# A change to a kernel

A Trainium2 kernel in raw Bass. Each change is traced through the code before it is run; then its result is given, and at the end why.

## The inputs

From the reference program:

~~~python
kernel_name = 'mk_gnn_resnorm_d2_gnn_r8_2a0757'
~~~

The reference program's inputs, by name, type and shape:

~~~text
x: float32 [12500, 128]
src: int32 [200000]
dst: int32 [200000]
edge_attr_128: float32 [200000, 128]
L0_gnn_W_l: float32 [128, 128]
L0_gnn_W_r: float32 [128, 128]
L0_gnn_att: float32 [4, 32]
L0_gnn_bias: float32 [128]
L0_gnn_ln_gamma: float32 [128]
L0_gnn_ln_beta: float32 [128]
L1_gnn_W1: float32 [128, 128]
L1_gnn_b1: float32 [128]
L1_gnn_W2: float32 [128, 128]
L1_gnn_b2: float32 [128]
~~~

## The kernel

This version passes the check below. Parts that the changes do not touch are left out, as marked.

~~~python
from contextlib import ExitStack
import concourse.bass as bass
from concourse import mybir
F32 = mybir.dt.float32
I32 = mybir.dt.int32
ALU = mybir.AluOpType
ACT = mybir.ActivationFunctionType
AX = mybir.AxisListType
P = 128
D = 128
H = 4
C = D // H
T = 8
# ... lines 14 to 16 left out
R = 5
HC = C + 1
WC = H * HC + H
NA = 48
DW = D + H
# ... lines 22 to 32 left out
class Group:
# ... lines 34 to 37 left out
    def times(self, a, b=0):
        return a * self.c + b if self.j is None else self.j * (self.u * a) + (a * self.c + b)
    def use(self, a, b, ring=U):
        at = a * (self.c // ring) + b
        return at if self.j is None else self.j * (a * (self.u // ring)) + at
    def at_least(self, n):
        return self.j is not None or self.c >= n
# ... lines 45 to 95 left out
def wait_alone(eng, waits, sem, value):
    eng.wait_ge(sem, value)
    eng.sem_inc(waits, 1)
class Chain:
# ... lines 100 to 103 left out
    def mark(self, ins):
        self.n += 1
        ins.then_inc(self.sem, 1)
    def link(self, ins):
        self.mark(ins)
        self.eng.wait_ge(self.sem, self.base + self.n)
def build(nc, a, out, edges, groups, blocks):
# ... lines 111 to 117 left out
    def tiles(g):
        return tiles_of_last if g.j is None and g.c == groups - 1 else T
    ctx = ExitStack()
    with ctx:
# ... lines 122 to 129 left out
        x1_table = nc.dram_tensor("x1_table", (nodes, D), F32, kind="Internal").ap()
        rows = [sb(f"rows{s}", [P, T, PITCH]) for s in range(U)]
        ident = sb("ident", [P, P])
        iota_i = sb("iota_i", [P, P], I32)
        node_row = sb("node_row", [P, P])
        ids_i = sb("ids_i", [P, blocks], I32)
        node_id = sb("node_id", [P, blocks])
        w_lr = sb("w_lr", [P, 2 * D + H])
        w1, w2 = sb("w1", [P, D]), sb("w2", [P, D])
        att = sb("att", [P, D])
        att_col = sb("att_col", [P, 1])
        att_heads = sb("att_heads", [P, NA])
        first_row = sb("first_row", [1, P])
        bias, gamma, beta, b2 = (sb(n, [P, D]) for n in ("bias", "gamma", "beta", "b2"))
        b1 = sb("b1", [P, 1])
        warm = sb("warm", [P, 1])
        one = sb("one", [P, 1])
        zero = sb("zero", [P, 1])
        eps = sb("eps", [P, 1])
        ends_i = sb("ends_i", [1, 2 * groups], I32)
        firsts = sb("firsts", [P, groups])
        first_f = sb("first_f", [1, groups])
        ones = sb("ones", [1, P])
        spans = sb("spans", [1, 2 * groups], I32)
        starts = sb("starts", [1, groups + EXTRA + 2], I32)
        spots = groups // U + LAST
        homes = sb("homes", [1, spots + 2], I32)
        xr = sb("xr", [P, blocks + 1, D])
        sums = sb("sums", [P, blocks, WC])
        e_self = sb("e_self", [P, blocks, H])
        src_idx = [sb(f"src_idx{s}", [P, T], I32) for s in range(U)]
        dst_near = [sb(f"dst_near{s}", [P, T + 2], I32) for s in range(U)]
        dst_row = [sb(f"dst_row{s}", [P, G + T], I32) for s in range(U)]
        xr_win = [sb(f"xr_win{s}", [P, D]) for s in range(U)]
        xr_more = sb("xr_more", [P, D])
        node_of = [sb(f"node_of{s}", [P, G]) for s in range(2)]
        edge_of = [sb(f"edge_of{s}", [P, T, P]) for s in range(2)]
        relu_h = [sb(f"relu_h{s}", [P, T, D]) for s in range(2)]
        prod = sb("prod", [P, T, D])
        wmsg = [sb(f"wmsg{s}", [P, T, WC]) for s in range(2)]
        win = sb("win", [P, WC])
        dst_big, dst_rel = [sb(f"dst_big{s}", [P, T + 2]) for s in range(2)], sb("dst_rel", [P, T])
        logits, fwd, run = (sb(n, [P, H * T]) for n in ("logits", "fwd", "run"))
        step_pen = sb("step_pen", [P, H * T + 1])
        pen_first, pen_last, is_last = ([sb(f"{n}{s}", [P, T]) for s in range(2)] for n in ("pen_first", "pen_last", "is_last"))
        row_pen = sb("row_pen", [H, 2, P])
        carry_f, carry_b = sb("carry_f", [H, P + 1]), sb("carry_b", [H, P + 1])
        from_f, from_b, top = sb("from_f", [P, H, T]), sb("from_b", [P, H, T]), sb("top", [P, H, T])
        shifted = sb("shifted", [P, H, T + 1])
        r_exp, first_node = sb("r_exp", [P, H]), sb("first_node", [P, U])
        last_node = sb("last_node", [P, U])
        carried = sb("carried", [1, WC])
        ph = [pb(f"ph{s}", [P, T, D]) for s in range(2)]
        pT1, pT2 = pb("pT1", [P, 512]), pb("pT2", [P, 512])
        pA = [pb(f"pA{s}", [P, 512]) for s in range(2)]
        def in_tiles(t, n=T):
            return t[:, 0:n * P].rearrange("n (t p) -> n p t", t=n)
        def by_head(t, n=T):
            return t[:, 0:H * n].rearrange("p (h t) -> p h t", h=H)
        node_more = prod[:, :, :].rearrange("p t d -> p (t d)")
        logit_all = pT2[:, 0:T * NA]
        products, logit = logit_all[:, 0:H * T], logits[:, :]
# ... lines 192 to 198 stand in the diff
        firsts_bank = pA[0][:, 0:groups]
        pool_waits, pe_waits, v_waits, sp_waits, act_waits = (
            nc.alloc_semaphore(n) for n in ("pool_waits", "pe_waits", "v_waits", "sp_waits", "act_waits"))
        sems = {}
        def S(name):
            if name not in sems:
                sems[name] = nc.alloc_semaphore(name)
            return sems[name]
        def end_phase(*kept):
            ending = [n for n in sems if n not in kept]
            nc.clear_and_free_semaphores([sems[n] for n in ending])
            nc.all_engine_barrier()
            for n in ending:
                del sems[n]
        x_pair = a["x"].rearrange("(q p b) d -> q p b d", b=2, p=P)
        xl_pair = xl_table.rearrange("(q p b) d -> q p b d", b=2, p=P)
        xl_again = xl_table[:, 0:D].rearrange("(q p b) d -> q p b d", b=2, p=P)
        x1_pair = x1_table.rearrange("(q p b) d -> q p b d", b=2, p=P)
        xr_rows = xr_table[0:nodes, :].rearrange("(q p b) d -> p q (b d)", b=2, p=P)
        sums_blocks = sums_table[0:nodes, :].rearrange("(j q p b) k -> j p q b k", q=UP, b=2, p=P)
        def slots(t, width=D):
            flat = t[:, 0:G].bitcast(F32) if t in dst_row else \
                t[:, :, :].rearrange("p t d -> p (t d)") if len(t.shape) == 3 else t[:, :]
            return [flat[:, k:k + 2 * width].rearrange("p (b d) -> p b d", b=2)
                    for k in range(0, G - 2 * width + 1, 2 * width)]
        row_slots = slots(rows[0]) + slots(rows[1]) + slots(rows[2]) + slots(rows[3])
        ring_x, ring_a = row_slots[0:2 * R], row_slots[2 * R:3 * R]
        ring_b = (slots(edge_of[0]) + slots(edge_of[1]))[0:R]
        ring_w = (slots(edge_of[0], DW) + slots(edge_of[1], DW))[0:R]
        ring_c = (slots(node_of[0]) + slots(node_of[1]))[0:R]
        ring_d = (slots(dst_row[0]) + slots(dst_row[1]))[0:R]
        ring_e = (slots(dst_row[2]) + slots(dst_row[3]))[0:R]
        def split(t):
            return t[:, :, :].rearrange("p (q b) k -> p q b k", b=2)
        xr_pair, e_self_pair, sums_pair = split(xr[:, 0:blocks, :]), split(e_self), split(sums)
        xr_of = xr[:, 0:blocks, :].rearrange("p (q b) d -> p q (b d)", b=2)
        def heads_of(t):
            return t.rearrange("p b (h c) -> p b h c", h=H)
        def two(t):
            return t[:, :].unsqueeze(1).to_broadcast([P, 2, D])
        with nc.Block() as block:
            @block.sync
            def _(sp):
                for t, n in ((w_lr[:, 0:D], "W_l"), (w_lr[:, DW:DW + D], "W_r")):
                    sp.dma_start(t, a[n]).then_inc(S("products_in"), 16)
                def load(q):
                    if q.at_least(2 * R):
                        sp.wait_ge(S("x_taken"), q.times(1, 1 - 2 * R))
                    s = q.c % (2 * R)
                    sp.dma_start(ring_x[s], x_pair[q.times(1)]).then_inc(S(f"x_in{s}"), 16)
                def store(q):
                    s = q.c % R
                    if q.j is None and q.c < AHEAD:
                        sp.dma_start(src_idx[q.c][:, :], bass.AP(a["src"].tensor, q.c * G, [[T, P], [1, T]]))\
                          .then_inc(S(f"src_in0{q.c}"), 16)
                    sp.wait_ge(S("xl_ready"), q.times(1, 1))
                    sp.dma_start(xl_pair[q.times(1)], ring_w[s]).then_inc(S(f"xl_out{s}"), 16)
                    if s == R - 1 and q.c % UP < R:
                        sp.wait_ge(S("xr_ready"), q.times(1, 1))
                        sp.dma_start(xr_rows[:, bass.ds(q.times(1, 1 - R), R), :], xr_of[:, bass.ds(q.times(1, 1 - R), R), :])\
                          .then_inc(S("xr_out"), 16)
                node_loop(sp, pairs, [(load, 0), (store, 7)])
            @block.gpsimd
            def _(pool):
# ... lines 263 to 288 left out
                pool.sem_inc(S("consts_made"), 1)
# ... lines 290 to 295 left out
            def _(pe):
                pe.wait_ge(S("ident_ready"), 1)
                def across(q):
                    pe.wait_ge(S(f"x_in{q.c % (2 * R)}"), q.use(16, 16, 2 * R))
                    if q.at_least(2):
                        pe.wait_ge(S("xT_ready"), q.times(1, -1))
                    for b in range(2):
                        ins = pe.transpose((pT1, pT2)[q.c % 2][:, b * P:(b + 1) * P], ring_x[q.c % (2 * R)][:, b, :],
                                           ident[:, :])
                    ins.then_inc(S("x_taken"), 1)
                def product(q):
                    pe.wait_ge(S("xT_ready"), q.times(1, 1))
                    if not q.at_least(1):
                        pe.wait_ge(S("products_in"), 32)
                        pe.wait_ge(S("linear_ready"), 1)
                    if q.at_least(2):
                        pe.wait_ge(S("xr_ready"), q.times(1, -1))
                        pe.wait_ge(S("self_added"), q.times(1, -1))
                    for b in range(2):
                        ins = pe.matmul(lr_bank[q.c % 2][:, b, 0:DW + D], ring_a[q.c % R][:, b, :], w_lr[:, :],
                                        start=True, stop=True)
                    ins.then_inc(S("lr_ready"), 1)
# ... lines 318 to 322 left out
            def _(act):
# ... lines 324 to 338 left out
                def copy_xT(q):
                    act.wait_ge(S("x_taken"), q.times(1, 1))
                    pT = (pT1, pT2)[q.c % 2]
                    act.activation(ring_a[q.c % R], pT[:, 0:2 * P].rearrange("p (b n) -> p b n", b=2), ACT.Copy)\
                       .then_inc(S("xT_ready"), 1)
                def copy_out(q):
                    s = q.c % R
                    act.wait_ge(S("lr_ready"), q.times(1, 1))
                    if q.at_least(R):
# ... lines 348 to 356 left out
            def _(v):
                done = 0
                def link(ins):
                    nonlocal done
                    done += 1
                    ins.then_inc(S("node_chain"), 1)
# ... lines 363 to 371 left out
                v.sem_inc(S("linear_ready"), 1)
# ... lines 373 to 422 left out
        flat_h = [t[:, :, :].rearrange("p t d -> p (t d)") for t in ph]
        sum_bank = [flat_h[1][:, 0:2 * D], flat_h[1][:, 0:2 * D], flat_h[0][:, 0:2 * D], pT1[:, 0:2 * D]]
        out_of_bank = [flat_h[1][:, 512:512 + 2 * D], flat_h[1][:, 512:512 + 2 * D], flat_h[0][:, 512:512 + 2 * D], pT2[:, 0:2 * D]]
# ... lines 426 to 433 left out
        def merge_phase(g):
            return 0 if not g.at_least(1) else (g.c - 1) % U + 1
        def merge_of(g):
            return Group(g.j, (g.c - 1) // U, 1)
# ... lines 438 to 451 left out
        def add_up(pe, bank, parts):
            for k, part in enumerate(parts):
                ins = pe.matmul(bank, ident[:, :], part, start=(k == 0), stop=(k == len(parts) - 1))
            return ins
# ... lines 456 to 465 left out
        def scaled(act, k, of, bank):
            st = piece(k, at_stat, 24).rearrange("p (b s) -> p b s", b=2)
            for b in range(2):
                ins = act.activation(in_two(of)[:, b, :], in_two(bank)[:, b, :], ACT.Identity,
                                     bias=st[:, b, 10:11], scale=st[:, b, 9:10])
            return ins
# ... lines 472 to 504 left out
        def stats_of(v, k, bank):
            st = piece(k, at_stat, 24).rearrange("p (b s) -> p b s", b=2)
            for b in range(2):
                ins = v.bn_stats(st[:, b, 0:6], in_two(bank)[:, b, :])
            return ins
        def variances(v, k0, k1, tag, n):
            wait_alone(v, v_waits, S(f"{tag}_stats"), n)
            for k in range(k0, k1):
                st = piece(k, at_stat, 24).rearrange("p (b s) -> p b s", b=2)
                for b in range(2):
                    ins = v.bn_aggr(st[:, b, 6:8], st[:, b, 0:6])
            ins.then_inc(S(f"{tag}_var"), 1)
# ... lines 517 to 547 left out
        with nc.Block() as block:
            @block.sync
            def _(sp):
# ... lines 551 to 555 left out
                def step(g, near):
                    if g.j is None and g.c >= groups:
                        return
                    if merge_phase(g) == 3:
                        m = merge_of(g)
                        sp.load([home], homes[0:1, bass.ds(m.times(1), 1)])
                        wait_alone(sp, sp_waits, S("e_out"), 16)
                        wait_alone(sp, sp_waits, S("m_residual"), m.times(1, 1))
# ... lines 564 to 566 left out
                    if g.at_least(1):
# ... lines 568 to 583 left out
                    if not g.at_least(1):
# ... lines 585 to 587 left out
                    if g.at_least(1) and not (g.j is None and g.c + AHEAD - 1 >= groups):
                        load_sources(sp, g + (AHEAD - 1))
                sweep(sp, groups, step, spans)
                last_homes = [sp.alloc_register(f"sp_home{k}") for k in range(LAST)]
                sp.load(last_homes, homes[0:1, spots - LAST:spots])
                for k in range(LAST):
                    load_rows(sp, last_homes[k], 1 + k, "last_rows_in")
                for s in range(BACK):
                    sp.wait_ge(S(f"rows_free0{s}"), groups // U + 1)
                    sp.dma_start(src_idx[s][:, :], bass.AP(a["src"].tensor, s * G, [[T, P], [1, T]]))\
                      .then_inc(S(f"src_in1{s}"), 16)
            @block.gpsimd
            def _(pool):
                tables_stored(pool, ("xl",))
                def gather(s, n):
                    for t in range(n):
                        pool.indirect_dma_start(rows[s][:, t, 0:DW], None, xl_table[:, :],
                                                bass.IndirectOffsetOnAxis(ap=src_idx[s][:, t:t + 1], axis=0))\
                            .then_inc(S(f"gathered0{s}"), 16)
                with pool.Fori(0, groups // U - 1) as j:
                    for s in range(U):
                        wait_alone(pool, pool_waits, S(f"src_in0{s}"), j * 16 + 16)
                        wait_alone(pool, pool_waits, S(f"rows_free0{s}"), j + 1)
                        gather(s, T)
                for s in range(U):
                    wait_alone(pool, pool_waits, S(f"src_in0{s}"), 16 * (groups // U))
                    wait_alone(pool, pool_waits, S(f"rows_free0{s}"), groups // U)
                    gather(s, tiles(Group(None, groups - U + s)))
            @block.tensor
            def _(pe):
                n, n_hide, n_in, n_sum, n_win = (pe.alloc_register(r) for r in
                                                 ("pe_n", "pe_n_hide", "pe_n_in", "pe_n_sum", "pe_n_win"))
                for r in (n_hide, n_in, n_sum, n_win):
                    pe.reg_mov(r, 0)
                count = lambda r: pe.snap(r, min_val=1, max_val=1 << 20)
                pe.sem_inc(S("xr_more_used"), 1)
                pe.sem_inc(S("node_more_used"), 1)
                pe.sem_inc(S("edge_more_used"), 1)
                pe.sem_inc(S("m_residual"), 1)
                def sources(g):
                    s, h = g.c % U, ph[0]
                    wait_alone(pe, pe_waits, S(f"gathered0{s}"), g.use(16 * T, 16 * tiles(g)))
                    if g.at_least(1):
                        pe.wait_ge(S("relu_ready"), g.times(2, 0))
                    for t in range(tiles(g)):
                        pe.matmul(h[:, t, :], rows[s][:, t, 0:D], ident[:, :], start=(t % 4 == 0), stop=False,
                                  is_transpose=True)
                def targets(g, span):
                    s, h = g.c % U, ph[0]
                    def product(xr_of, one_hot, stop):
                        by_tile = one_hot.rearrange("n (t p) -> n t p", t=T)
                        return [pe.matmul(h[:, k:min(k + 4, tiles(g)), :], xr_of[:, :], by_tile[:, k:min(k + 4, tiles(g)), :],
                                          start=False, stop=stop) for k in range(0, tiles(g), 4)]
                    def further():
                        pe.reg_add(n_hide, n_hide, 1)
                        pe.reg_add(n_in, n_in, 16)
                        wait_alone(pe, pe_waits, S("node_more_made"), count(n_hide))
                        pe.wait_ge(S("xr_more_in"), count(n_in))
                        product(xr_more, node_more, False)[-1].then_inc(S("xr_more_used"), 1)
                        wait_alone(pe, pe_waits, S("xr_more_used"), count(n_hide) + 1)
                        pe.sem_inc(S("node_more_used"), 1)
                    further_windows(pe, n, span, further)
                    pe.wait_ge(S(f"xr_in{s}"), g.use(16, 16))
# ... lines 651 to 665 stand in the diff
                    return pe.transpose(pens_across[:, P:2 * P], pen_last[g.c % 2][:, 0:1].to_broadcast([P, H]), ident[:, :])
                def sum_up(g, span):
                    w = wmsg[g.c % 2]
                    def visit(k):
                        pe.reg_add(n_win, n_win, 1)
                        for t in range(tiles(g)):
                            ins = pe.matmul(pA[k][:, 0:WC], edge_of[k][:, t, :], w[:, t, :],
                                            start=(t == 0), stop=(t == tiles(g) - 1))
                        return ins
                    def further():
                        pe.reg_add(n_sum, n_sum, 1)
                        wait_alone(pe, pe_waits, S("edge_more_made"), count(n_sum))
                        visit(1).then_inc(S("edge_more_used"), 1)
                        wait_alone(pe, pe_waits, S("edge_more_used"), count(n_sum) + 1)
                        pe.sem_inc(S("summed"), 1)
                        wait_alone(pe, pe_waits, S("win_ready"), count(n_win))
                    further_windows(pe, n, span, further)
                    pe.wait_ge(S("edge_of_made"), g.times(1, 1))
                    ins = visit(0)
                    if not (g.j is None and g.c + 2 >= groups):
                        ins = turn_pens(g + 2)
                    ins.then_inc(S("summed"), 1)
                def pick_last(g):
                    wait_alone(pe, pe_waits, S("win_ready"), count(n_win))
                    pe.matmul(pick, last_node[:, g.c % U:g.c % U + 1], win[:, :], start=True, stop=True)\
                      .then_inc(S("picked"), 1)
                def merge_combine(m, k):
                    pe.wait_ge(S("late_in"), 112)
                    pe.wait_ge(S("m_agg"), m.times(1, 1))
                    combine(pe, k).then_inc(S("m_added"), 1)
                def merge_residual(m, k):
                    pe.wait_ge(S("m_gamma"), m.times(1, 1))
                    residual(pe, k).then_inc(S("m_residual"), 1)
                for _ in range(24):
                    pe.matmul(pA[0][:, 0:P], ident[:, :], ident[:, :], start=True, stop=True)
                pe.matmul(pA[1][:, 256:512], ident[:, :], w_lr[:, 0:256], start=True, stop=True)
                def step(g, near):
                    more = not (g.j is None and g.c >= groups)
                    beyond = not (g.j is None and g.c + 1 >= groups)
                    if not g.at_least(1):
# ... lines 706 to 712 stand in the diff
                        pe.wait_ge(S("run_ready"), g.times(1, 1))
                        run_h = by_head(run, tiles(g))
                        pe.transpose(pT1[0:H, 0:P], run_h[:, :, tiles(g) - 1], ident[:, :])
                        pe.transpose(pT1[0:H, P:2 * P], run_h[:, :, 0], ident[:, :]).then_inc(S("ends_across"), 1)
                    if beyond:
                        targets(g + 1, near(g + 1))
                    if more:
                        wait_alone(pe, pe_waits, S("carry_ready"), g.times(1, 1))
                        pe.transpose(back[:, 0:H], carry_f[:, 0:P], ident[0:H, 0:H])
                        pe.transpose(back[:, H:2 * H], carry_b[:, 1:P + 1], ident[0:H, 0:H])\
# ... lines 723 to 732 stand in the diff
                        pick_last(g + -1)
                    if merge_phase(g) == 3:
                        merge_residual(merge_of(g), 0)
                sweep(pe, groups, step, spans)
            @block.scalar
            def _(act):
                n, n_win, n_out, node = (act.alloc_register(r) for r in ("act_n", "act_n_win", "act_n_out", "act_node"))
                act.reg_mov(n_win, 0)
                act.reg_mov(n_out, 0)
# ... lines 742 to 747 stand in the diff
                    act.dma_start(t[:, :], a[of]).then_inc(S("late_in"), 16)
                act.dma_start(b1[:, :], a["b1"].rearrange("(p o) -> p o", o=1)).then_inc(S("late_in"), 16)
                def merge_load(m):
                    wait_alone(act, act_waits, S("win_out"), count(n_out) + 16)
                    load_sums(act, home, 0, "m_sums_in")
                def next_home(m):
                    act.load([home], homes[0:1, bass.ds(m.times(1, 1), 1)])
                def merge_exp(m, k0, k1):
                    act.wait_ge(S("m_exp_in"), m.times(1, 1))
                    raise_pair(act, k0, k1).then_inc(S("m_exp"), 1)
                def merge_scale(m, k):
                    act.wait_ge(S("m_a_offset"), m.times(1, 1))
                    scaled(act, k, sum_bank[k], sum_bank[k]).then_inc(S("m_a_normed"), 1)
                def merge_out(m, k, start):
# ... lines 762 to 768 stand in the diff
                def store_pads():
                    for first, deep, parts in pads:
                        act.dma_start(bass.AP(sums_table.tensor, first * WC, [[deep * WC, parts], [WC, deep], [1, WC]]),
                                      win[0:parts, :].unsqueeze(1).to_broadcast([parts, deep, WC])).then_inc(S("sums_padded"), 16)
                def pads_stored():
                    act.wait_ge(S("sums_padded"), 16 * len(pads))
                    act.sem_inc(S("win_out"), 16)
                def store_e():
                    act.dma_start(e_table.rearrange("(q p b) h -> p q (b h)", p=P, b=2),
                                  e_self[:, :, :].rearrange("p (q b) h -> p q (b h)", b=2)).then_inc(S("e_out"), 16)
                def relu(g):
                    for half, k in enumerate(range(0, tiles(g), 4)):
                        to = min(k + 4, tiles(g))
                        act.wait_ge(S("h_ready"), g.times(2, half + 1))
                        act.activation(relu_h[0][:, k:to, :], ph[0][:, k:to, :], ACT.Relu, scale=1.0 - GAT_SLOPE)\
                           .then_inc(S("relu_ready"), 1)
                def take_pens():
                    act.activation(row_pen[:, :, :], pens_across.rearrange("h (k p) -> h k p", k=2), ACT.Copy)\
                       .then_inc(S("row_pen_made"), 1)
                def keep(g, span, between):
                    def visit(k):
                        act.reg_add(n_win, n_win, 1)
                        act.reg_add(n_out, n_out, 16)
                        act.wait_ge(S("summed"), count(n_win))
                        act.wait_ge(S("win_out"), count(n_out))
                        act.activation(win[:, :], pA[k][:, 0:WC], ACT.Copy).then_inc(S("win_ready"), 1)
                        if k == 0 and not (g.j is None and g.c + 2 >= groups):
                            take_pens()
                        if merge_phase(g + 1) == 1:
                            wait_alone(act, act_waits, S("m_sums_in"), merge_of(g + 1).times(16, 16))
                        act.wait_ge(S("win_ready"), count(n_win))
                        at = act.snap(node, min_val=0, max_val=nodes - 1)
                        act.dma_start(bass.AP(sums_table.tensor, at * WC, [[WC, P], [1, WC]]), win[:, :])\
                           .then_inc(S("win_out"), 16)
                    def further():
                        visit(1)
                        act.reg_add(node, node, P)
                    act.reg_mov(node, span[0])
                    further_windows(act, n, span, further)
                    between()
                    visit(0)
                def exponentials(g):
                    act.wait_ge(S("shifted_ready"), g.times(1, 1))
                    heads, exps = wmsg[g.c % 2][:, 0:tiles(g), 0:H * HC].rearrange("p t (h k) -> p t h k", k=HC), shifted[:, :, 0:tiles(g)]
                    act.activation(weights[:, :, 0:tiles(g)], exps, ACT.Exp)
                    act.activation(heads[:, :, :, C], exps.rearrange("p h t -> p t h"), ACT.Exp)
                    act.activation(r_exp[:, :], shifted[:, :, T], ACT.Exp).then_inc(S("weights_ready"), 1)
                def enlarge(g):
                    act.wait_ge(S(f"near_in0{g.c % U}"), g.use(16, 16))
                    n = tiles(g) + 2
                    act.activation(dst_big[g.c % 2][:, 0:n], dst_near[g.c % U][:, 0:n], ACT.Copy, scale=BIG).then_inc(S("big_made"), 1)
                def distance(g):
                    s = g.c % U
                    act.wait_ge(S(f"row_in0{s}"), g.use(16, 16))
                    act.wait_ge(S("first_made"), g.times(1, 1))
                    if g.at_least(2):
                        act.wait_ge(S("h_ready"), g.times(2, -2))
                    ids = dst_row[s][:, 1:1 + tiles(g) * P].rearrange("n (p t) -> n p t", t=tiles(g))
                    act.activation(in_tiles(node_of[g.c % 2], tiles(g)), ids, ACT.Abs, scale=-1.0, bias=first_node[:, s:s + 1])\
                       .then_inc(S("distance_made"), 1)
                def node_one_hot(g):
                    of = node_of[g.c % 2][:, 0:tiles(g) * P]
                    act.wait_ge(S("distance_made"), g.times(1, 1))
                    act.activation(of, of, ACT.Relu, scale=-1.0, bias=one[:, :]).then_inc(S("node_of_made"), 1)
                def step(g, near):
                    later = not (g.j is None and g.c + 2 >= groups)
                    if not g.at_least(1):
# ... lines 836 to 844 left out
                    if merge_phase(g) == 1:
                        merge_load(merge_of(g))
                    if merge_phase(g) == 3:
                        merge_scale(merge_of(g), 0)
# ... lines 849 to 852 left out
                    def exp_now():
                        if not (g.j is None and g.c >= groups):
                            exponentials(g)
                        if merge_phase(g) == 1:
                            merge_exp(merge_of(g), 0, 1)
                        if merge_phase(g) == 2:
                            guess(act, 0, 1, "m_a", merge_of(g).times(1, 1))
                        if merge_phase(g) == 4:
                            guess(act, 0, 1, "m_b", merge_of(g).times(1, 1))
                    if g.at_least(1):
# ... lines 863 to 873 left out
                    if merge_phase(g) == 4:
                        merge_out(merge_of(g), 0, home)
                        next_home(merge_of(g))
# ... lines 877 to 880 left out
                wait_alone(act, act_waits, S("win_out"), count(n_out))
# ... lines 882 to 884 left out
            def _(v):
# ... lines 886 to 890 left out
                for s in range(U):
                    v.sem_inc(S(f"rows_free0{s}"), 1)
                v.sem_inc(S("dst_taken0"), U)
                v.sem_inc(S("src_taken0"), U)
                soft = Chain(v, S("soft_chain"))
                v.tensor_copy(near_row, node_row[:, :]).then_inc(S("near_row_made"), 1)
                v.wait_ge(S("near_row_made"), 1)
                link = Chain(v, S("head_chain")).link
                def homes_of_merges():
# ... lines 900 to 910 left out
                    v.sem_inc(S("homes_made"), 1)
# ... lines 912 to 957 left out
                def maxima(g):
                    soft.at(g.times(SOFT_LINKS))
                    v.wait_ge(S("products_ready"), g.times(1, 1))
# ... lines 961 to 975 left out
                def carry(g):
                    if g.at_least(1):
# ... lines 978 to 992 left out
                def edge_one_hot(g, span):
# ... lines 994 to 997 left out
                    one_hot = lambda k: v.tensor_tensor(edge_of[k][:, 0:n_of, :], dst_rel[:, 0:n_of].unsqueeze(2).to_broadcast([P, n_of, P]),
                                                        near_row.unsqueeze(1).to_broadcast([P, n_of, P]), ALU.is_equal)
# ... lines 1000 to 1008 left out
                    one_hot(0).then_inc(S("edge_of_made"), 1)
                def shift(g):
                    w = wmsg[g.c % 2]
                    v.wait_ge(S("carry_back"), g.times(1, 1))
                    n = tiles(g)
                    top_n, from_fn, from_bn = top[:, :, 0:n], from_f[:, :, 0:n], from_b[:, :, 0:n]
                    v.tensor_tensor(from_fn, back[:, 0:H].unsqueeze(2).to_broadcast([P, H, n]),
                                    pen_first[g.c % 2][:, 0:n].unsqueeze(1).to_broadcast([P, H, n]), ALU.add)
                    soft.link(v.tensor_tensor(from_bn, back[:, H:2 * H].unsqueeze(2).to_broadcast([P, H, n]),
                                              pen_last[g.c % 2][:, 0:n].unsqueeze(1).to_broadcast([P, H, n]), ALU.add))
                    soft.link(v.tensor_tensor(top_n, from_fn, by_head(run, n), ALU.max))
                    soft.link(v.tensor_tensor(top_n, top_n, from_bn, ALU.max))
                    v.tensor_tensor(w[:, 0:n, H * HC:WC], top_n.rearrange("p h t -> p t h"),
                                    is_last[g.c % 2][:, 0:n].unsqueeze(2).to_broadcast([P, n, H]), ALU.mult)
                    v.tensor_tensor(shifted[:, :, T], from_f[:, :, 0], top[:, :, 0], ALU.subtract)
                    v.tensor_tensor(shifted[:, :, 0:n], by_head(logit, n), top_n, ALU.subtract)\
                     .then_inc(S("shifted_ready"), 1)
                    wait_alone(v, v_waits, S("shifted_ready"), g.times(1, 1))
                    assert soft.n == SOFT_LINKS
                merging = Chain(v, S("merge_chain"))
                def merge_in(m, k0, k1):
                    merging.at(m.times(7))
                    wait_alone(v, v_waits, S("m_rows_in"), m.times(48, 48))
                    v.wait_ge(S("m_sums_in"), m.times(16, 16 * (k1 - k0)))
                    weights_in(v, k0, k1, merging.link).then_inc(S("m_exp_in"), 1)
                def merge_weigh(m, k0, k1):
                    merging.at(m.times(7), 3)
                    v.wait_ge(S("m_exp"), m.times(1, 1))
                    weights_out(v, k0, k1, merging.link)
                    for k in range(k0, k1):
                        weighted(v, k).then_inc(S("m_agg"), 1)
                def merge_stats(m, k, tag):
                    if tag == "m_a":
                        v.wait_ge(S("m_added"), m.times(1, 1))
                    else:
                        v.wait_ge(S("m_residual"), m.times(1, 2))
                    statistics(v, k, sum_bank[k] if tag == "m_a" else out_of_bank[k], tag, m.times(1, 1))
                def merge_root(m, k0, k1, tag):
                    refine(v, k0, k1, tag, m.times(1, 1)).then_inc(S(f"{tag}_offset"), 1)
                def merge_gamma(m, k):
                    v.wait_ge(S("late_in"), 112)
                    v.wait_ge(S("m_a_normed"), m.times(1, 1))
                    by_gamma(v, k).then_inc(S("m_gamma"), 1)
                def clear_neighbours(m):
                    n = (blocks + 1) * P - m.c * clear if m.j is None else clear
                    v.tensor_copy(neigh_t[:, bass.ds(m.times(clear), min(n, clear))], zero[:, :].to_broadcast([P, min(n, clear)]))
                def step(g, near):
                    last = g + -1
                    more = not (g.j is None and g.c >= groups)
                    if not g.at_least(1):
                        prepare(g)
                        first_of(g)
                        homes_of_merges()
                        first_of(g + 1)
                        starts_of_steps()
                        further_one_hots(g, near(g))
                    if more:
                        maxima(g)
                    if not (g.j is None and g.c + 1 >= groups):
                        further_one_hots(g + 1, near(g + 1))
                    if g.at_least(1):
                        carry(last)
                    if more:
# ... lines 1072 to 1077 stand in the diff
                        prepare(g + 1)
                    if more:
                        shift(g)
                    phase, m = merge_phase(g), merge_of(g)
                    if phase == 1:
                        merge_in(m, 0, 1)
                    if phase == 2:
                        merge_stats(m, 0, "m_a")
                    if phase == 3:
                        merge_gamma(m, 0)
                        clear_neighbours(m)
                    if phase == 4:
                        merge_stats(m, 0, "m_b")
                    if more:
                        weigh(g)
                    if phase == 1:
                        merge_weigh(m, 0, 1)
                    if phase == 2:
                        merge_root(m, 0, 1, "m_a")
                    if phase == 4:
                        merge_root(m, 0, 1, "m_b")
                sweep(v, groups, step, spans)
                v.wait_ge(S("last_rows_in"), 48 * LAST)
                for f in range(LAST):
                    v.tensor_tensor(in_two(piece(1 + f, at_norm)), in_two(piece(1 + f, at_x)), two(bias), ALU.add)
                for f in range(LAST):
                    v.tensor_tensor(in_two(piece(1 + f, at_out)), in_two(piece(1 + f, at_x)), two(beta), ALU.add)
        end_phase("last_rows_in", "last_sums_in", "x1_out", *[f"src_in1{s}" for s in range(BACK)])
        def of_last(at):
            return msets[:, 1:1 + LAST, at:at + 2 * D]
        def last_pieces():
            return [(1 + f, b) for f in range(LAST) for b in range(2)]
        def stat_of(k, b):
            return piece(k, at_stat, 24).rearrange("p (b s) -> p b s", b=2)[:, b, :]
        def row_of(k, at, b):
            return in_two(piece(k, at))[:, b, :]
        with nc.Block() as block:
            @block.tensor
            def _(pe):
                def rest_products(start, n, n16):
                    wait_alone(pe, pe_waits, S("rest_agg"), n())
                    combine(pe, 0).then_inc(S("rest_added"), 1)
                    wait_alone(pe, pe_waits, S("rest_gamma"), n())
                    residual(pe, 0).then_inc(S("rest_residual"), 1)
                left_over(pe, "pe0l", rest_products, homes[:, spots:spots + 2], SPAN)
            @block.scalar
            def _(act):
                span = [act.alloc_register(f"act0l_{n}") for n in ("start", "count")]
                act.load(span, homes[:, spots:spots + 2])
                act.wait_ge(S("last_exp_in"), 1)
                raise_pair(act, 1, 1 + LAST).then_inc(S("last_exp"), 1)
                guess(act, 1, 1 + LAST, "last_a", 1)
                guess(act, 1, 1 + LAST, "last_b", 1)
                for f in range(LAST):
                    wait_alone(act, act_waits, S("last_made"), 1 + f)
                    wait_alone(act, act_waits, S("x1_out"), 16 * (spots - LAST + 1 + f))
                    act.dma_start(at_rows(x1_table, act, act_last[f], D), piece(1 + f, at_out)).then_inc(S("x1_out"), 16)
                wait_alone(act, act_waits, S("x1_out"), 16 * spots + 16)
                n64 = act.alloc_register("act_n64")
                act.reg_mov(n64, 64)
                def rest_scales(start, n, n16):
                    load_rows(act, start, 0, "rest_rows_in")
                    load_sums(act, start, 0, "rest_rows_in")
                    wait_alone(act, act_waits, S("rest_rows_in"), act.snap(n64, min_val=64, max_val=1 << 20))
                    act.reg_add(n64, n64, 64)
                    act.sem_inc(S("rest_ready"), 1)
                    wait_alone(act, act_waits, S("rest_exp_in"), n())
                    raise_pair(act, 0, 1).then_inc(S("rest_exp"), 1)
                    guess(act, 0, 1, "rest_a", n())
                    wait_alone(act, act_waits, S("rest_a_offset"), n())
                    scaled(act, 0, sum_bank[0], sum_bank[0]).then_inc(S("rest_a_normed"), 1)
                    guess(act, 0, 1, "rest_b", n())
                    wait_alone(act, act_waits, S("rest_b_offset"), n())
                    scaled(act, 0, piece(0, at_out), out_of_bank[0]).then_inc(S("rest_b_normed"), 1)
                    wait_alone(act, act_waits, S("rest_b_normed"), n())
                    act.dma_start(at_rows(x1_table, act, start, D), piece(0, at_out)).then_inc(S("rest_out"), 16)
                    wait_alone(act, act_waits, S("rest_out"), n16())
                left_over(act, "act0l", rest_scales, homes[:, spots:spots + 2], SPAN, span)
            @block.vector
            def _(v):
                last = Chain(v, S("last_chain"))
                def inverse_root(tag, after):
                    for k, b in last_pieces():
                        ins = v.bn_stats(stat_of(k, b)[:, 0:6], row_of(k, after, b))
                    ins.then_inc(S(f"{tag}_stats"), 1)
# ... lines 1163 to 1178 left out
                for k, b in last_pieces():
                    ins = v.scalar_tensor_tensor(row_of(k, at_self, b), row_of(k, at_agg, b), stat_of(k, b)[:, 6:7],
                                                 gamma[:, :], ALU.subtract, ALU.mult)
                last.link(ins)
                for k, b in last_pieces():
                    ins = v.scalar_tensor_tensor(row_of(k, at_agg, b), row_of(k, at_self, b), stat_of(k, b)[:, 9:10],
                                                 row_of(k, at_out, b), ALU.mult, ALU.add)
                last.link(ins)
                inverse_root("last_b", at_agg)
                for k, b in last_pieces():
                    ins = v.tensor_scalar(row_of(k, at_out, b), row_of(k, at_agg, b), stat_of(k, b)[:, 6:7],
                                          stat_of(k, b)[:, 9:10], ALU.subtract, ALU.mult)
                    if b == 1:
                        ins.then_inc(S("last_made"), 1)
                def rest_steps(start, n, n16):
                    links = [0]
                    def link(ins):
                        links[0] += 1
                        ins.then_inc(S(f"rest_link{links[0]}"), 1)
# ... lines 1198 to 1200 left out
                    v.sem_inc(S("rest_exp_in"), 1)
# ... lines 1202 to 1221 left out
        banks = [t[:, 0:P] for t in (pA[0], pA[1], pT1, pT2)]
        more_bank, row_bank = ph[0][:, 0, :], ph[1][:, 0, :]
        across_bank, z_bank, out_bank = ph[0][:, 1, :], ph[0][:, T // 2, :], ph[1][:, T // 2, :]
# ... lines 1225 to 1234 left out
        with nc.Block() as block:
            @block.sync
            def _(sp):
# ... lines 1238 to 1245 left out
                def load(g):
                    s, n = g.c % U, tiles(g)
                    sp.wait_ge(S("neigh_summed"), g.times(1, 1))
                    if g.at_least(BACK):
# ... lines 1250 to 1282 left out
            def _(pe):
                n, n_sum = pe.alloc_register("pe1_n"), pe.alloc_register("pe1_n_sum")
                pe.reg_mov(n_sum, 0)
                pe.sem_inc(S("neigh_summed"), U)
                def visit(bank, s, one_hot, n):
                    for k, m in enumerate((attr[s], rows[s][:, :, 0:D])):
                        for t in range(n):
                            ins = pe.matmul(bank, m[:, t, :], one_hot[:, t, :], start=(k == 0 and t == 0),
                                            stop=(k == 1 and t == n - 1))
                    return ins
                pe.sem_inc(S("x1_used"), U)
                pe.sem_inc(S("z_made"), 2)
# ... lines 1295 to 1339 left out
            def _(act):
                act.sem_inc(S("normed"), 1)
                act.sem_inc(S("rows_out"), 32)
# ... lines 1343 to 1356 left out
                def finish(k, start):
# ... lines 1358 to 1363 left out
                    wait_alone(act, act_waits, S("normed"), k.times(1, 2))
                    wait_alone(act, act_waits, S("rows_out"), k.times(16, 32))
# ... lines 1366 to 1372 left out
                wait_alone(act, act_waits, S("rows_out"), 16 * windows + 32)
                act.sem_inc(S("left_done"), 1)
                def finish_left(start, n, n16):
                    st = stat[0][:, 0, :]
                    wait_alone(act, act_waits, S("left_z"), n())
                    bias_to(h_slot[0], "left_zb")
                    wait_alone(act, act_waits, S("left_var"), n())
                    root(st, "left_std")
                    wait_alone(act, act_waits, S("left_offset"), n())
                    scale(out_slot[0], st, "left_normed")
                    wait_alone(act, act_waits, S("left_normed"), n())
                    act.dma_start(out_rows(start), out_slot[0]).then_inc(S("left_out"), 16)
                    wait_alone(act, act_waits, S("left_out"), n16())
                    act.sem_inc(S("left_done"), 1)
                left_over(act, "act1l", finish_left, left, P)
            @block.vector
            def _(v):
# ... lines 1390 to 1392 left out
                v.sem_inc(S("added"), U)
                v.sem_inc(S("hT_made"), 1)
                v.sem_inc(S("act_made"), 1)
# ... lines 1396 to 1515 left out
~~~

## The check

Each version is built for the chip and then run in the instruction-level simulator with its race detector on. The run must end, and the outputs must be finite and agree with the reference within bounds. A version can fail by a data race, a semaphore race, a deadlock, NaN or inf, wrong values, a read of memory that it has not written, or a refusal by the build. The simulator fills memory that was never written with NaN and refuses most reads of bytes that still belong to an earlier tile.

## Change 1, to the kernel above

~~~diff
--- before.py
+++ after.py
@@ -192,7 +192,7 @@
         last_step_pen = sb("last_step_pen", [P, H * tiles_of_last + 1])
         back = pT1[:, 3 * P:3 * P + 2 * H]
         weights = by_head(pT1[:, 2 * P:2 * P + H * T])
-        near_row = pT2[:, T * NA:T * NA + P]
+        near_row = ph[1][:, 3 * T // 4, :]
         pick = pA[1][0:1, 256:256 + WC]
         pens_across = pA[0][0:H, 256:256 + 2 * P]
         lr_bank = [t[:, :, :].rearrange("p t d -> p (t d)").rearrange("p (b k) -> p b k", b=2) for t in ph]
@@ -651,15 +651,16 @@
                     pe.wait_ge(S("node_of_made"), g.times(1, 1))
                     for ins in product(xr_win[s], node_of[g.c % 2][:, :], True):
                         ins.then_inc(S("h_ready"), 1)
-                def attend(g):
-                    if g.at_least(1):
+                def attend(g, half):
+                    out_t = logit_all[:, 0:tiles(g) * NA].rearrange("p (h t) -> p t h", t=tiles(g))
+                    if half == 0 and g.at_least(1):
                         pe.wait_ge(S("logits_made"), g.times(1, 0))
-                    out_t = logit_all[:, 0:tiles(g) * NA].rearrange("p (h t) -> p t h", t=tiles(g))
-                    for t in range(tiles(g)):
-                        if t % 4 == 0:
-                            pe.wait_ge(S("relu_ready"), g.times(2, 1 + t // 4))
+                    if 4 * half < tiles(g):
+                        pe.wait_ge(S("relu_ready"), g.times(2, 1 + half))
+                    for t in range(4 * half, min(4 * half + 4, tiles(g))):
                         ins = pe.matmul(out_t[:, t, :], relu_h[0][:, t, :], att_heads[:, :], start=(t == 0), stop=(t == tiles(g) - 1))
-                    ins.then_inc(S("products_ready"), 1)
+                        if t == tiles(g) - 1:
+                            ins.then_inc(S("products_ready"), 1)
                 def turn_pens(g):
                     pe.wait_ge(S("pens_made"), g.times(1, 1))
                     pe.transpose(pens_across[:, 0:P], pen_first[g.c % 2][:, tiles(g) - 1:tiles(g)].to_broadcast([P, H]), ident[:, :])
@@ -706,7 +707,8 @@
                         turn_pens(g).then_inc(S("first_turned"), 1)
                         sources(g)
                         targets(g, near(g))
-                        attend(g)
+                        attend(g, 0)
+                        attend(g, 1)
                     if beyond:
                         sources(g + 1)
                     if more:
@@ -723,10 +725,12 @@
                           .then_inc(S("carry_back"), 1)
                     if merge_phase(g) == 2:
                         merge_combine(merge_of(g), 0)
+                    if beyond:
+                        attend(g + 1, 0)
                     if g.at_least(1):
                         sum_up(g + -1, near(g + -1))
                     if beyond:
-                        attend(g + 1)
+                        attend(g + 1, 1)
                     if not g.at_least(1):
                         turn_pens(g + 1).then_inc(S("first_turned"), 1)
                     if g.at_least(1):
@@ -742,6 +746,7 @@
                 count = lambda r: act.snap(r, min_val=1, max_val=1 << 20)
                 home = act.alloc_register("act_home")
                 act.sem_inc(S("x1_out"), 16)
+                act.sem_inc(S("m_b_normed"), 1)
                 for t, of in ((bias, "bias"), (gamma, "gamma"), (beta, "beta"), (b2, "b2")):
                     act.dma_start(t[:, :], a[of].partition_broadcast(P)).then_inc(S("late_in"), 16)
                 for t, of in ((w1, "W1"), (w2, "W2")):
@@ -762,7 +767,7 @@
                     act.wait_ge(S("m_b_offset"), m.times(1, 1))
                     act.wait_ge(S("x1_out"), m.times(16, 16))
                     scaled(act, k, piece(k, at_out), out_of_bank[k]).then_inc(S("m_b_normed"), 1)
-                    wait_alone(act, act_waits, S("m_b_normed"), m.times(1, 1))
+                    wait_alone(act, act_waits, S("m_b_normed"), m.times(1, 2))
                     act.dma_start(at_rows(x1_table, act, start, D), piece(k, at_out)).then_inc(S("x1_out"), 16)
                 pads = [(0, SPAN // P, P)] + [(real, (nodes + P - real) // P, P)]
                 pads.append((nodes + P - (nodes + P - real) % P, 1, (nodes + P - real) % P))
@@ -1072,6 +1077,8 @@
                         across(g)
                     if not (g.j is None and g.c + 2 >= groups):
                         first_of(g + 2)
+                    if merge_phase(g) == 1:
+                        v.wait_ge(S("m_b_normed"), merge_of(g).times(1, 1))
                     if g.at_least(1):
                         edge_one_hot(last, near(last))
                     if not (g.j is None and g.c + 1 >= groups):
~~~

### Trace

1. The hunks, in order.
- `near_row` moves from `pT2[:, 384:512]` to `ph[1][:, 6, :]`, [P, 128] fp32.
- `attend` gains `half`: half 0 does tiles 0 to 3, half 1 tiles 4 to 7. It touches `pT2`, `relu_h[0]`, `relu_ready`, `logits_made` and `products_ready`.
- The first step calls both halves.
- Later steps call `attend(g + 1, 0)` before `sum_up(g + -1)` and `attend(g + 1, 1)` after it.
- ACT adds one to `m_b_normed` at the start.
- `merge_out` now waits for `m + 2` on it.
- VectorE waits for `m_b_normed >= m + 1` in phase 1, before `edge_one_hot`.

2. Space and banks. `ph[1]` has 1024 fp32 per partition, two banks. Tile 6 is flat columns 768 to 895, in the second bank. `sum_bank[0]` is columns 0 to 255 of the first bank. `out_of_bank[0]` is `flat_h[1][:, 512:768]`, the second bank, ending where `near_row` begins. Bytes are disjoint, but the bank is shared. Groups write their h tiles to `ph[0]` only (`s, h = g.c % U, ph[0]`). The operand is fp32 in PSUM, and in the one-hot the other input, `dst_rel`, is SBUF, so there is one PSUM tensor input.

3. Who writes `near_row` first? `v.tensor_copy(near_row, node_row[:, :]).then_inc(S("near_row_made"), 1)` with a wait just after. The first phase uses `ph[1]` as `lr_bank[1]`. The loss of `near_row` to those products is excluded, since the copy belongs to the later phase, whose start is separated by a barrier. The residual's matmul with start clears written-bits over the bank, but the Trainium skill's PSUM page says that only bits are cleared and unaddressed data stays. The constants survive.

4. The split accumulation. In a full group t = 0 has `start=True`, t = 7 has `stop=True` and carries `products_ready`. Half 0 waits `relu_ready >= 2g + 1`, half 1 `2g + 2`, as before. Between the halves `sum_up` writes `pA[0]` or `pA[1]`, and `turn_pens` writes `pens_across` in `pA[0]`. No PE write lands in `pT2` between them, so the bits there stay. With a last group of at most four tiles, half 0 ends at `tiles(g) - 1` and increments, and half 1 has an empty loop and skips the wait. One increment per group in both shapes.

5. Can half 0 overwrite logits still being read? For g + 1 it waits `logits_made >= g + 1`, the same count as before, which `maxima(g)` is expected to give; its body is left out. `shift` reads `by_head(logit, n)`, and `logit` is `logits[:, :]` in SBUF. `back` and `weights` are in `pT1`. The old second reader of the `pT2` bank was `near_row`, now gone. No printed reader collides with the early half.

6. Can the early half deadlock? PE in step g needs `relu_ready >= 2(g+1) + 1` before `sum_up(g - 1)`. `relu(g + 1)` needs only `h_ready`, given by `targets(g + 1)` earlier in the same PE step. `keep` on ACT waits `summed`, so the call of `relu(g + 1)` must stand before `keep(g - 1)`. That call is in the lines left out of ACT's `step` (849 to 852 or 863 to 873). Four of those lines precede `exp_now`, where it would fit; the printed text does not decide. VectorE's `carry_ready` for the step comes from work before `edge_one_hot`, with no need of `sum_up`.

7. `m_b_normed` counts. Start gives 1; merge m gives one increment, on the second of the two `scaled` instructions. After merge m the value is m + 2, matching `m.times(1, 2)`. VectorE at g = 1 waits for 1, met by the start. At g = 5, m = 1, it waits for 2, merge 0's end. In the middle, m = 10 waits for 11, merge 9's end. Every increment is on ACT, in order, and each merge is further separated by `m_b_offset`. There is no ambiguous increment.

8. Does that wait close a cycle? Merge 0's `merge_out` is in ACT's step 4 and needs `m_b_offset` from VectorE's step 4 and `x1_out >= 16`, set at the start. VectorE waits in step 5. Nothing printed in ACT's step 4 needs the one-hot of VectorE's step 5. No cycle.

9. Bank sharing, ACT against VectorE. `merge_out` reads `out_of_bank` in phase 4 after `m_b_offset`, which VectorE gives after that step's one-hot. The next one-hot is in phase 1, behind the new wait. The PSUM page counts even read against read as a collision, and this wait separates the pair. `further_one_hots` runs before the wait; whether it reads `near_row` is left out.

10. Bank sharing, PE against VectorE. `merge_residual` runs at the end of phase 3 after `m_gamma`, which VectorE gives after that step's one-hot. The next one-hot is in phase 4. In an ordinary step `across(g)` precedes it, and by its name takes the ends that PE turns with `ends_across` in that step, behind the residual in PE's order. Its wait is left out.

11. The last step needs its own look. The gather's tail shows that groups is a multiple of four, so g = groups is phase 4 and `more` is false. `across` is skipped, but `edge_one_hot(last, ...)` still runs. PE issues `pick_last(groups - 2)` and then the residual in the step before. If `carry(last)` waits only for `picked`, the residual may still be writing the second bank. The waits of `carry` (978 to 992) and `edge_one_hot` (994 to 997) are left out. This is an open place, with disjoint bytes and a possible bank overlap, not a proven fault.

12. Weighing. Group splitting, counts and the new wait all close. The two open places are the position of `relu(g + 1)` and the final residual against the final one-hot; each depends on unseen lines, and the second would be a bank conflict. The riskiest new access is the read of `near_row` beside `out_of_bank`, closed against ACT by `v.wait_ge(S("m_b_normed"), merge_of(g).times(1, 1))`. The forecast is a pass, with a data race as the main alternative.

Verdict before the run: it passes the check (chance of passing: 62 in 100).

### Result

The version failed with a data race.

~~~text
PsumBankConflict: PSUM bank conflict (core 0): DVE READ(ph1) and the earlier PE WRITE(ph1) both use PSUM bank 3, partitions 0-31, and nothing orders them: the earlier instruction is PE instruction #7017 and engine DVE is only synchronized with PE instructions through #7014.
Prior Instruction I-2815 :  PE Matmult out=[dt.float32@ph1_set+512:[[1024, 128], [1, 256]]] in=[dt.float32@sums_set+6056:[[13600, 128], [1, 256]], dt.float32@ident_set:[[128, 128], [1, 128]]] start_tensor_calc=False stop_tensor_calc=True tile_size=(128, 128) tile_position=(0, 0)  update:S[m_residual]++1
Current Instruction I-4637 : DVE TensorTensor out=[dt.float32@edge_of0_set:[[1024, 128], [1, 384]]] in=[dt.float32@dst_rel_set:[[8, 128], [1, 3], [0, 128]], dt.float32@ph1_set+768:[[1024, 128], [0, 3], [1, 128]]] op=AluOpType.is_equal  update:S[edge_of_made]++1
~~~

## Trying a fix

Step 11 found it: PE #7017 is the residual's matmul at `ph1+512`, raising `m_residual`; the DVE `is_equal` reads `near_row` at `ph1+768` for three tiles, synchronized only through #7014. Phase 4 needs that residual's count before `edge_one_hot`, where `across` is skipped.

~~~diff
--- before.py
+++ after.py
@@ -1080,4 +1080,6 @@
                     if merge_phase(g) == 1:
                         v.wait_ge(S("m_b_normed"), merge_of(g).times(1, 1))
+                    if merge_phase(g) == 4:
+                        v.wait_ge(S("m_residual"), merge_of(g).times(1, 2))
                     if g.at_least(1):
                         edge_one_hot(last, near(last))
~~~

One initial count plus merges 0 to m make `m_residual` m + 2, so the wait covers the reported matmul. That residual needs `m_gamma` from VectorE's preceding step, so no cycle appears; the next increment follows a later `m_gamma`. `merge_stats` already makes the same wait later in the step. No space or increment is added. The remaining risk is another conflict after the last one-hot, in lines left out. Chance of passing: 90 in 100.

The patched version passed the check.

The pass confirms that the wait orders the reported pair; the patched version was not run on a chip. It cures the fault and keeps the change; the last one-hot can no longer overlap the residual. The cause's "Phase 4 needs ... where `across` is skipped" is too wide: `if more:` skips it only at g = groups. Earlier phase 4 steps get the wait too; whether that adds order rests on `across`, left out.

## Why change 1 failed

The deciding rule is in the message and the Trainium skill's PSUM page: a TensorE write and a VectorE read in one bank and quadrant at once raise a collision and can return wrong data, disjoint columns included. A chip would be harmed whenever the two overlap in time (not run). In the passing kernel `near_row` was in `pT2`, a bank no residual of this phase writes.

The trace in hindsight. Step 11 reached the right place, then closed as "an open place", resting on the unseen waits of `carry` and `edge_one_hot`, and step 12's forecast of a pass was false.

The printed PE code narrows those waits. After `merge_residual`, PE's next work in step g = groups is `sum_up(g + -1, ...)`, which stops at `pe.wait_ge(S("edge_of_made"), g.times(1, 1))` for this very one-hot. Unless a further window runs, the printed PE code raises nothing for VectorE between but `m_residual` itself; the bodies of `sweep` and `further_windows` are left out. A wait on `picked` comes too early in PE's order, and one on that step's final `summed` would be circular. In the failing version the only printed VectorE wait for this residual, `v.wait_ge(S("m_residual"), m.times(1, 2))`, stands after the one-hot.

Step 6's doubt about `relu(g + 1)` was no fault under the check: the patched version has the same split `attend` and ended its run. The counts in step 7 and the column ranges in step 2 hold.

To carry over. When a long-lived PSUM constant moves into a bank that another engine still reads or writes in the same quadrants, check each of its reads against those accesses, above all in the drain step, where calls that ordered earlier steps may be skipped. For each pair, look for an increment given when the earlier access completes, or after that, which the later access waits for.
